# A change to a kernel

A Trainium2 kernel in Tile. Each change is traced through the code before it is run; then its result is given, and at the end why.

## The inputs

From the reference program:

~~~python
kernel_name = 'mk_conv_preact_d4_conv_nchw384_098fb3'
~~~

The reference program's inputs, by name, type and shape:

~~~text
x: float32 [8, 384, 32, 32]
L0_conv_in_proj_w: float32 [1536, 384]
L0_conv_conv_w: float32 [768, 3]
L0_conv_conv_b: float32 [768]
L0_conv_x_proj_w: float32 [56, 768]
L0_conv_dt_proj_w: float32 [768, 24]
L0_conv_dt_proj_b: float32 [768]
L0_conv_A_log: float32 [768, 16]
L0_conv_D: float32 [768]
L0_conv_out_proj_w: float32 [384, 768]
L1_conv_fft_filter: float32 [384, 8, 5]
L1_conv_w_in: float32 [384, 384]
L1_conv_w_dw: float32 [384, 1, 3, 3]
L1_conv_w_out: float32 [384, 192]
L2_conv_ln_w: float32 [384]
L2_conv_ln_b: float32 [384]
L2_conv_in_proj_w: float32 [1536, 384]
L2_conv_conv_w: float32 [768, 3]
L2_conv_conv_b: float32 [768]
L2_conv_x_proj_w: float32 [56, 768]
L2_conv_dt_proj_w: float32 [768, 24]
L2_conv_dt_proj_b: float32 [768]
L2_conv_A_log: float32 [768, 16]
L2_conv_D: float32 [768]
L2_conv_out_proj_w: float32 [384, 768]
L2_conv_mlp_w1: float32 [1536, 384]
L2_conv_mlp_b1: float32 [1536]
L2_conv_mlp_w2: float32 [384, 1536]
L2_conv_mlp_b2: float32 [384]
L3_conv_k: float32 [384, 1, 3, 3]
~~~

## The kernel

This version passes the check below.

~~~python
from collections import deque
from contextlib import ExitStack
import numpy as np
import concourse.bass as bass
import concourse.tile as tile
from concourse import mybir
from concourse._compat import with_exitstack
F32 = mybir.dt.float32
AF = mybir.ActivationFunctionType
ALU = mybir.AluOpType
PSUM = bass.MemoryType.PSUM
DRAM = bass.MemoryType.DRAM
P = 128
B, C, H, W = 8, 384, 32, 32
L = H * W
KC = C // P
DI = 2 * C
ND = DI // P
NS = 16
R = C // 16
DT0 = 2 * NS
RX = DT0 + 1 + R
T = 512
NCH = L // T
FF = 4 * C
NF = FF // P
Q96 = C // 4
PS = 8
GS = C // 32
GN_EPS = 1e-5
LN_EPS = 1e-5
E8 = 8
NSUB = 4
NQ = ND * NSUB
QUADS = [(k, s) for k in range(ND) for s in range(NSUB)]
NH = ND // 2
NEAR = [(k, m) for k in range(KC) for m in range(KC) if abs(k - m) <= 1]
AHEAD = 3
NDT = 7
NBANK = 3
SHARE = {"l0_": ((2, 2, 2, 2), (2, 2, 2, 2)), "l2_": ((2, 2, 2, 2), (2, 2, 2, 2))}
SET_EXP = "natural_log_exp_and_others"
def _flat(ap):
    return ap.rearrange("p a b -> p (a b)")
def _img(ap):
    return ap.rearrange("p (h w) -> p h w", w=W)
WAIT = "wait"
NEXT = "next"
EARLY = "early"
ROOM = {"l0_": (5.2, 3.0), "turn": (6.4, 3.0), "l2_": (6.4, 3.0)}
class Meter:
    def __init__(self, engine, work, key):
        self._engine, self._work, self._key = engine, work, key
    def __getattr__(self, name):
        call = getattr(self._engine, name)
        def counted(out_, *args, **kw):
            columns = 1
            for n in out_.shape[1:]:
                columns *= n
            self._work[self._key] += 0.1 + columns / 830
            return call(out_, *args, **kw)
        return counted
class Jobs:
    def __init__(self, work):
        self.work, self.jobs, self.needs = work, [], {}
        self.room = [0.0, 0.0]
    def add(self, kind, gen, first, last):
        self.jobs.append({"kind": kind, "gen": gen, "first": first, "last": last, "had": [], "got": None})
    def need(self, job):
        past, n = self.needs.get(job["kind"], ()), len(job["had"])
        return past[n] if n < len(past) else (1.0, 0.3)
    def piece(self, job):
        before = list(self.work)
        got = next(job["gen"], self)
        if got is WAIT:
            return False
        took = tuple(x - y for x, y in zip(self.work, before))
        job["had"].append(took)
        self.room = [x - y for x, y in zip(self.room, took)]
        job["got"] = got
        if got is self:
            self.needs[job["kind"]] = job["had"]
            self.jobs.remove(job)
        return True
    def in_order(self):
        return sorted(self.jobs, key=lambda job: job["last"])
    def begin(self, room):
        self.room = [max(min(x, y / 8), -y) + y for x, y in zip(self.room, room)]
        early = [job for job in self.in_order() if job["got"] is EARLY]
        for job in self.jobs:
            if job["got"] is NEXT:
                job["got"] = None
        if early:
            self.piece(early[0])
    def step(self, t, most=None):
        most = most and self.work[0] + most
        went = True
        while went and not (most and self.work[0] >= most):
            went = False
            for job in self.in_order():
                need = self.need(job)
                if job["got"] is None and job["first"] <= t and all(
                    y == 0 or x >= y - 0.1 for x, y in zip(self.room, need)
                ):
                    went = self.piece(job)
                    if went:
                        break
    def until(self, done):
        while not done():
            if not any(self.piece(job) for job in self.in_order()):
                raise RuntimeError("no job goes on")
@with_exitstack
def tile_conv_preact_d4(ctx: ExitStack, tc: tile.TileContext, a: dict, out: bass.AP):
    nc = tc.nc
    ctx.enter_context(tc.manual_schedule())
    const = ctx.enter_context(tc.tile_pool(name="const", bufs=1))
    dram = ctx.enter_context(tc.tile_pool(name="dram", bufs=1, space=DRAM))
    wk = ctx.enter_context(tc.tile_pool(name="wk", bufs=1))
    psg = ctx.enter_context(tc.tile_pool(name="psg", bufs=NBANK, space=PSUM))
    psa = ctx.enter_context(tc.tile_pool(name="psa", bufs=1, space=PSUM))
    psy = ctx.enter_context(tc.tile_pool(name="psy", bufs=1, space=PSUM))
    live = {"ps": 0, "dt": 0, "x": 0, "spm": False}
    work = [0.0, 0.0]
    jobs = Jobs(work)
    vector = Meter(nc.vector, work, 1)
    def mm(out_, lhsT, rhs, start=True, stop=True):
        columns = 1
        for n in rhs.shape[1:]:
            columns *= n
        work[0] += columns / 600
        nc.tensor.matmul(out_, lhsT, rhs, start=start, stop=stop)
    def ps_tile(name):
        while live["ps"] >= NBANK:
            yield WAIT
        live["ps"] += 1
        return psg.tile([P, 512], F32, tag="ps", name=name)
    def ps_done():
        live["ps"] -= 1
    def pipe(units, deep=2):
        flying = []
        units = deque(units)
        while units or flying:
            went = bool(flying)
            for f in list(flying):
                if f["stages"]:
                    f["stages"].popleft()(f["ps"])
                settle(f)
                if not f["stages"]:
                    flying.remove(f)
            if units and live["ps"] < NBANK and len(flying) < deep:
                went = True
                name, stages = units.popleft()
                live["ps"] += 1
                ps = psg.tile([P, 512], F32, tag="ps", name=name)
                stages[0](ps)
                f = {"stages": deque(stages[1:]), "ps": ps, "bank": True}
                settle(f)
                if f["stages"]:
                    flying.append(f)
            if units or flying:
                yield None if went else WAIT
    def settle(f):
        if f["bank"] and (not f["stages"] or f["stages"][0] is None):
            f["bank"] = False
            ps_done()
            if f["stages"]:
                f["stages"].popleft()
    def both(*stages):
        def run(ps):
            for stage in stages:
                stage(ps)
        return run
    act_set = {"now": None}
    def act(out_, in_, func, **kw):
        if func in (AF.Exp, AF.Ln):
            if act_set["now"] != "exp":
                nc.scalar.preload_act_table_set(SET_EXP)
                act_set["now"] = "exp"
        elif func not in (AF.Identity, AF.Copy, AF.Square, AF.Abs):
            act_set["now"] = func
        nc.scalar.activation(out_, in_, func, **kw)
    def exp_again():
        nc.scalar.preload_act_table_set(SET_EXP)
        act_set["now"] = "exp"
    def rsqrt(out_, in_, eps):
        act(out_, in_, AF.Ln, bias=eps)
        act(out_, out_, AF.Exp, scale=-0.5)
    gmat = const.tile([P, len(NEAR), P], F32, name="gmat")
    nc.sync.dma_start(gmat, a["c_group"].rearrange("q p c -> p q c"))
    sely = const.tile([P, NSUB, 32], F32, name="sely")
    nc.sync.dma_start(sely, a["c_sely"])
    selr = const.tile([P, NSUB, P], F32, name="selr")
    nc.sync.dma_start(selr, a["c_selr"])
    one_row = const.tile([RX, 1], F32, name="one_row")
    nc.sync.dma_start(one_row, a["c_one"])
    eps_gn = const.tile([P, 1], F32, name="eps_gn")
    nc.vector.memset(eps_gn, GN_EPS)
    eps_ln = const.tile([P, 1], F32, name="eps_ln")
    nc.vector.memset(eps_ln, LN_EPS)
    eye = const.tile([P, P], F32, name="eye")
    nc.sync.dma_start(eye, a["c_eye"])
    carry = const.tile([P, 4 * NQ], F32, name="carry")
    vec2 = const.tile([P, 48], F32, name="vec2")
    nc.sync.dma_start(vec2, a["l23_vec"])
    ln_w, ln_b, b1, b2 = (
        vec2[:, 0:3], vec2[:, 3:6], vec2[:, 6 : 6 + NF], vec2[:, 18:21],
    )
    dw3 = vec2[:, 21:48].rearrange("p (k t) -> p k t", t=9)
    ln_mean = const.tile([P, P], F32, name="ln_mean")
    nc.vector.memset(ln_mean, 1.0 / C)
    dAs = [psa.tile([P, T], F32, name=f"dA{j}") for j in range(4)]
    x_mid = dram.tile([B, C, L], F32, name="x_mid")
    def group_stats(block, all_read=lambda: None, between=None):
        st = wk.tile([P, KC, 2, 6], F32, tag="st", name="st", bufs=2)
        mv = wk.tile([P, KC, 2], F32, tag="mv", name="mv", bufs=2)
        for h in range(2):
            for k in range(KC):
                v, then = block(h, k)
                vector.bn_stats(st[:, k, h, :], v)
                then()
                if h == 1 and k == KC - 1:
                    all_read()
                yield between
        for k in range(KC):
            vector.bn_aggr(mv[:, k, :], _flat(st[:, k]))
        yield NEXT
        def group_mean(v):
            ps = yield from ps_tile("ps_gn")
            for m in range(KC):
                ks = [k for k, m_ in NEAR if m_ == m]
                for k in ks:
                    mm(
                        ps[:, m : m + 1],
                        gmat[:, NEAR.index((k, m)), :],
                        v[:, k, :],
                        start=k == ks[0],
                        stop=k == ks[-1],
                    )
            return ps[:, 0:KC].unsqueeze(2)
        ps = yield from group_mean(mv[:, :, 0:1])
        nmean = wk.tile([P, KC, 1], F32, tag="gnm", name="gnm", bufs=2)
        act(nmean, ps, AF.Copy, scale=-1.0)
        ps_done()
        dv = wk.tile([P, KC, 1], F32, tag="gdv", name="gdv", bufs=2)
        nc.gpsimd.tensor_add(dv, mv[:, :, 0:1], nmean)
        nc.gpsimd.tensor_mul(dv, dv, dv)
        nc.gpsimd.tensor_add(dv, dv, mv[:, :, 1:2])
        yield NEXT
        ps = yield from group_mean(dv)
        rstd = wk.tile([P, KC, 1], F32, tag="grstd", name="grstd", bufs=3)
        rsqrt(rstd, ps, eps_gn)
        ps_done()
        nbias = wk.tile([P, KC, 1], F32, tag="gnb", name="gnb", bufs=3)
        nc.gpsimd.tensor_mul(nbias, nmean, rstd)
        yield NEXT
        return rstd, nbias
    def group_norm(dst, src, k, stats):
        rstd, nbias = stats
        act(dst, src, AF.Identity, scale=rstd[:, k, :], bias=nbias[:, k, :])
    def load_rows(tile_, src, k=KC):
        nc.sync.dma_start(tile_, src.rearrange("(k p) l -> p k l", k=k))
    def load_mamba(pre):
        w = {}
        w["vec"] = wk.tile([P, ND, 4], F32, tag="w_vec", name="w_vec", bufs=2)
        nc.sync.dma_start(w["vec"], a[pre + "vec"])
        w["A"] = wk.tile([P, 4 * NQ], F32, tag="w_A", name="w_A", bufs=2)
        nc.sync.dma_start(w["A"], a[pre + "A"])
        w["in"] = wk.tile([P, KC, 2 * DI], F32, tag="w_in", name="w_in")
        for k in range(KC):
            nc.sync.dma_start(w["in"][:, k, :], a[pre + "in_proj"][k * P : (k + 1) * P, :])
        w["x"] = wk.tile([P, ND, RX], F32, tag="w_x", name="w_x")
        load_rows(w["x"], a[pre + "x_proj"], ND)
        w["dt"] = wk.tile([RX, DI], F32, tag="w_dt", name="w_dt")
        nc.sync.dma_start(w["dt"][DT0:RX, :], a[pre + "dt_proj"])
        nc.sync.dma_start(w["dt"][0:DT0, 0 : 2 * P], a["c_selbc"])
        act(w["A"], w["A"], AF.Exp)
        vector.tensor_scalar_mul(w["A"], w["A"], -1.0)
        return w
    def load_diagonal(w, pre):
        w["D"] = wk.tile([P, ND, P], F32, tag="w_D", name="w_D")
        nc.sync.dma_start(w["D"], a[pre + "D"].rearrange("d p q -> p d q"))
    def load_out(w, pre):
        w["out"] = wk.tile([P, ND, C], F32, tag="w_out", name="w_out")
        load_rows(w["out"], a[pre + "out_proj"], ND)
    def depthwise(pool, rows, todo):
        taps = [(n, t) for n in range(len(todo)) for t in range(9)]
        def diagonal(q):
            if q < len(taps):
                n, t = taps[q]
                d = pool.tile([P, rows], F32, tag="diag", name="diag", bufs=4)
                act(d[:rows], eye[:rows, :rows], AF.Copy, scale=todo[n][0][:, t : t + 1])
                return d[:rows]
        ready = deque(diagonal(q) for q in range(3))
        yield NEXT
        for q, (n, t) in enumerate(taps):
            if t == 0:
                ps = yield from ps_tile("ps_dw")
            _, window, take = todo[n]
            ready.append(diagonal(q + 3))
            mm(
                _img(ps[:rows]), ready.popleft(), window(t // 3, t % 3), start=t == 0,
                stop=t == 8,
            )
            if t == 8:
                take(ps[:rows])
                ps_done()
            if t % 3 == 2:
                yield
    def load_half(s):
        x = wk.tile([P, KC, T], F32, tag="xf", name="xf")
        load_rows(x, s["src"][s["b"], :, s["c"] * T : (s["c"] + 1) * T])
        return x
    def measure(s):
        blocks = [(h, k) for h in range(2) for k in range(KC)]
        loaded = {}
        def load(q):
            if q < len(blocks):
                h, k = blocks[q]
                x = loaded[h, k] = wk.tile([P, T], F32, tag="spm", name="xk", bufs=2)
                nc.sync.dma_start(
                    x, s["src"][s["b"], k * P : (k + 1) * P, h * T : (h + 1) * T]
                )
        live["spm"] = True
        load(0)
        load(1)
        yield NEXT
        def block(h, k):
            return loaded.pop((h, k)), lambda: load(blocks.index((h, k)) + 2)
        def all_read():
            live["spm"] = False
        s["stats"] = yield from group_stats(block, all_read, NEXT)
    def project(s, d, at):
        def run(ps):
            for k in range(KC):
                mm(
                    ps,
                    s["w"]["in"][:, k, at + d * P : at + (d + 1) * P],
                    s["xn"][:, k, :],
                    start=k == 0,
                    stop=k == KC - 1,
                )
        return run
    def gates(s, h):
        while "normed" not in s or (
            h == 0 and s["n"] > 0 and "half" not in chunks[s["n"] - 1]
        ):
            yield WAIT
        z = s["z", h] = wk.tile([P, NH, T], F32, tag="z", name="z", bufs=2)
        def evict(d):
            return lambda ps: act(z[:, d, :], ps, AF.Copy)
        yield from pipe(
            ("ps_z", [both(project(s, h * NH + d, DI), evict(d))]) for d in range(NH)
        )
        yield EARLY
        act(_flat(z), _flat(z), AF.Silu)
        exp_again()
        s["gates", h] = True
        yield
    def layer_norm(xn):
        ps = yield from ps_tile("ps_ln")
        for k in range(KC):
            mm(ps, ln_mean, xn[:, k, :], start=k == 0, stop=k == KC - 1)
        for k in range(KC):
            vector.tensor_sub(xn[:, k, :], xn[:, k, :], ps)
        ps_done()
        yield NEXT
        while live["spm"]:
            yield WAIT
        ps = yield from ps_tile("ps_lv")
        for k in range(KC):
            sq = wk.tile([P, T], F32, tag="spm", name="sq", bufs=2)
            act(sq, xn[:, k, :], AF.Square)
            mm(ps, ln_mean, sq, start=k == 0, stop=k == KC - 1)
        rsqrt(ps, ps, eps_ln)
        yield
        for k in range(KC):
            vector.scalar_tensor_tensor(
                xn[:, k, :], xn[:, k, :], ln_w[:, k : k + 1], ps, ALU.mult, ALU.mult
            )
        ps_done()
        yield NEXT
        for k in range(KC):
            act(xn[:, k, :], xn[:, k, :], AF.Identity, bias=ln_b[:, k : k + 1])
        yield NEXT
    def front(s):
        c, n = s["c"], s["n"]
        while n > 0 and ("gates", 1) not in chunks[n - 1]:
            yield WAIT
        xn = s["xn"] = load_half(s)
        if n % (B * NCH) == 0:
            layer_w[s["pre"]] = load_mamba(s["pre"])
        w = s["w"] = layer_w[s["pre"]]
        vec = w["vec"]
        yield NEXT
        for k in range(KC):
            group_norm(xn[:, k, :], xn[:, k, :], k, chunks[n - c]["stats"])
        yield NEXT
        if s["pre"] == "l2_":
            yield from layer_norm(xn)
        s["normed"] = True
        while n > 1 and "free" not in chunks[n - 2]:
            yield WAIT
        uh = s["u"] = [wk.tile([P, NH, T], F32, tag="u", name="u", bufs=4) for _ in range(2)]
        u = [uh[d // NH][:, d % NH, :] for d in range(ND)]
        if c < NCH - 1:
            s["xt"] = wk.tile([P, ND, 2], F32, tag="xt", name="xt")
        def tap(d):
            def run(ps):
                act(u[d], ps, AF.Identity, scale=vec[:, d, 2:3], bias=vec[:, d, 3:4])
                if c < NCH - 1:
                    act(s["xt"][:, d, :], ps[:, T - 2 : T], AF.Copy)
            return run
        def taps(d):
            def run(ps):
                for j in (1, 2):
                    vector.scalar_tensor_tensor(
                        u[d][:, j:T], ps[:, 0 : T - j], vec[:, d, 2 - j : 3 - j],
                        u[d][:, j:T], ALU.mult, ALU.add,
                    )
            return run
        yield from pipe(
            ("ps_in", [both(project(s, d, 0), tap(d), taps(d))]) for d in range(ND)
        )
        if c > 0:
            prev = chunks[n - 1]["xt"]
            hal = wk.tile([P, ND, 3], F32, tag="hal", name="hal")
            nc.gpsimd.tensor_mul(
                hal[:, :, 0:2], prev, vec[:, :, 0:1].to_broadcast([P, ND, 2])
            )
            nc.gpsimd.tensor_mul(hal[:, :, 2:3], prev[:, :, 1:2], vec[:, :, 1:2])
            nc.gpsimd.tensor_add(hal[:, :, 0:1], hal[:, :, 0:1], hal[:, :, 2:3])
            for h in range(2):
                nc.gpsimd.tensor_add(
                    uh[h][:, :, 0:2], uh[h][:, :, 0:2], hal[:, h * NH : (h + 1) * NH, 0:2]
                )
        yield EARLY
        for h in range(2):
            act(_flat(uh[h]), _flat(uh[h]), AF.Silu)
        exp_again()
        yield NEXT
        ps = yield from ps_tile("ps_x")
        for d in range(ND):
            mm(ps[:RX, :], w["x"][:, d, :], u[d], start=d == 0, stop=d == ND - 1)
        dbc = wk.tile([RX, T], F32, tag="dbc", name="dbc")
        act(dbc, ps[:RX, :], AF.Identity, bias=one_row)
        ps_done()
        yield NEXT
        bc = s["bc"] = wk.tile([P, 2, T], F32, tag="bc", name="bc", bufs=2)
        s["dt"], s["dud"] = {}, {}
        def spread(j):
            return both(
                lambda ps: mm(ps, w["dt"][0:DT0, j * P : (j + 1) * P], dbc[0:DT0, :]),
                lambda ps: act(bc[:, j, :], ps, AF.Copy),
            )
        def step_dt(d):
            got = {}
            def log(ps):
                mm(ps, w["dt"][DT0:RX, d * P : (d + 1) * P], dbc[DT0:RX, :])
                v = got["m"] = wk.tile([P, T], F32, tag="spm", name="spm", bufs=2)
                act(v, ps, AF.Abs)
                act(v, v, AF.Exp, scale=-1.0)
                act(v, v, AF.Ln, bias=1.0)
            def plus(ps):
                v = s["dt"][d] = wk.tile([P, T], F32, tag="dt", name="dt", bufs=NDT)
                vector.scalar_tensor_tensor(v, ps, 0.0, got["m"], ALU.max, ALU.add)
            def times_u(ps):
                v = got["du"] = wk.tile([P, T], F32, tag="du", name="du", bufs=2)
                nc.gpsimd.tensor_mul(v, s["dt"][d], u[d])
            def spill(ps):
                to = s["dud"][d] = dram.tile(
                    [NSUB * E8, 4, T], F32, tag="dud", name="dud", bufs=2 * ND
                )
                for j in range(4):
                    nc.sync.dma_start(to[:, j, :], got["du"][32 * j : 32 * (j + 1), :])
            return [both(log, plus), None, both(times_u, spill)]
        yield from pipe([("ps_bc", [spread(j)]) for j in range(2)])
        yield
        flying = []
        for d in range(ND):
            while live["dt"] >= NDT or live["spm"]:
                yield WAIT
            live["dt"] += 1
            flying.append(pipe([("ps_dt", step_dt(d))]))
            flying = [f for f in flying if next(f, f) is not f]
            yield NEXT
        while flying:
            flying = [f for f in flying if next(f, f) is not f]
            yield NEXT
    def begin(s, i):
        k, sub = QUADS[i]
        t = s["g", i] = wk.tile([P, 4, T], F32, tag="g", name="g", bufs=AHEAD + 1)
        nc.sync.dma_start(
            _flat(t),
            s["dud"][k][E8 * sub : E8 * (sub + 1)].rearrange("e j t -> e (j t)")
            .unsqueeze(0).to_broadcast([NS, E8, 4 * T]),
        )
    def times(s, i):
        for j in (0, 2):
            g = s["g", i][:, j : j + 2, :]
            nc.gpsimd.tensor_mul(
                g, g, s["bc"][:, 0, :].unsqueeze(1).to_broadcast([P, 2, T])
            )
    def decay(s, i):
        k, sub = QUADS[i]
        for j in range(4):
            rows = slice(32 * j, 32 * (j + 1))
            mm(dAs[j], selr[rows, sub, :], s["dt"][k][rows, :])
        if sub == NSUB - 1:
            live["dt"] -= 1
        for j in range(4):
            act(dAs[j], dAs[j], AF.Exp, scale=s["w"]["A"][:, 4 * i + j : 4 * i + j + 1])
    def scan(s, i):
        g = s["g", i]
        own = SHARE[s["pre"]][s["c"]][i % NSUB]
        for j in range(4):
            q = 4 * i + j
            nc.vector.tensor_tensor_scan(
                dAs[j] if j < own else g[:, j, :],
                dAs[j],
                g[:, j, :],
                0.0 if s["c"] == 0 else carry[:, q : q + 1],
                ALU.mult,
                ALU.add,
            )
            if j < own:
                if s["c"] < NCH - 1:
                    nc.vector.tensor_copy(carry[:, q : q + 1], dAs[j][:, T - 1 : T])
                nc.vector.tensor_mul(g[:, j, :], dAs[j], s["bc"][:, 1, :])
        if s["c"] < NCH - 1:
            nc.vector.tensor_copy(
                carry[:, 4 * i + own : 4 * i + 4].unsqueeze(2), g[:, own:4, T - 1 : T]
            )
        g = g[:, own:4, :]
        nc.gpsimd.tensor_mul(
            g, g, s["bc"][:, 1, :].unsqueeze(1).to_broadcast([P, 4 - own, T])
        )
    def gather(s, i):
        k, sub = QUADS[i]
        if sub == 0:
            s["y", k] = psy.tile([P, T], F32, tag="y", name="y")
        y = s["y", k]
        g = s.pop(("g", i))
        for j in range(4):
            mm(y[32 * j : 32 * (j + 1), :], sely[:, sub, :], g[:, j, :], sub == 0, False)
        if sub == NSUB - 1:
            u = s["u"][k // NH][:, k % NH, :]
            mm(y, s["w"]["D"][:, k, :], u, start=False)
            nc.vector.tensor_mul(u, y, s["z", k // NH][:, k % NH, :])
            if k == NH - 1:
                s["half"] = True
    def out_proj(s):
        while live["x"] == 3 or s["n"] > 0 and "ended" not in chunks[s["n"] - 1]:
            yield WAIT
        live["x"] += 1
        x = s["x"] = wk.tile([P, KC, T], F32, tag="x", name="x", bufs=3)
        load_rows(x, s["src"][s["b"], :, s["c"] * T : (s["c"] + 1) * T])
        last = s["pre"] == "l2_"
        if last:
            while "done" not in chunks[B * NCH - 1]:
                yield WAIT
            if p2 is None:
                open_p2()
            s["weights"] = weights()
            s["t"] = [p2.tile([P, T], F32, tag="t", name="t", bufs=3) for _ in range(KC)]
        def part(m, h):
            def run(ps):
                for d in range(h * NH, (h + 1) * NH):
                    mm(
                        ps, s["w"]["out"][:, d, m * P : (m + 1) * P],
                        s["u"][h][:, d % NH, :], start=d == 0, stop=d == ND - 1,
                    )
            return run
        def stages(m):
            if last:
                return [part(m, 0), both(part(m, 1), lambda ps: act(s["t"][m], ps, AF.Copy))]
            return [
                part(m, 0),
                both(part(m, 1), lambda ps: vector.tensor_add(x[:, m, :], ps, x[:, m, :])),
            ]
        yield from pipe(("ps_out", stages(m)) for m in range(KC))
        s["free"] = True
    def finish(s):
        yield from out_proj(s)
        t = NQ * s["n"]
        if s["n"] == B * NCH - 1:
            load_out(layer_w["l2_"], "l2_")
        if s["pre"] == "l2_":
            yield from mlp(s)
        s["ended"] = True
        if s["pre"] == "l2_":
            if s["c"] == NCH - 1:
                jobs.add("layer3", layer3(s), 0, t + 3 * NQ - 1)
        elif s["c"] == NCH - 1:
            until = 2 * NQ + 3 if s["n"] == B * NCH - 1 else 3 * NQ - 2
            jobs.add("layer1", layer1(s), 0, t + until)
    p2 = None
    ph = ExitStack()
    p1 = ph.enter_context(tc.tile_pool(name="p1", bufs=1))
    w1in = p1.tile([P, KC, C], F32, name="w1in")
    w1out = p1.tile([Q96, 2, C], F32, name="w1out")
    w1dw = p1.tile([Q96, 4, 9], F32, name="w1dw")
    dft = p1.tile([P, P], F32, name="dft")
    idft = p1.tile([P, P], F32, name="idft")
    gain = p1.tile([P, C], F32, name="gain")
    tp = p1.tile([Q96, 4, H + 2, W + 2], F32, name="tp")
    def load_layer1():
        load_rows(w1in, a["l1_w_in"])
        load_rows(w1out, a["l1_w_out"], 2)
        load_rows(w1dw, a["l1_w_dw"], 4)
        nc.sync.dma_start(dft, a["c_dft"])
        nc.sync.dma_start(idft, a["c_idft"])
        filt = p1.tile([40, C], F32, tag="tpix", name="filt", bufs=2)
        spread = p1.tile([40, P], F32, tag="tpix", name="spread", bufs=2)
        nc.sync.dma_start(filt, a["l1_filter"])
        nc.sync.dma_start(spread, a["c_spread"])
        yield
        ps = yield from ps_tile("ps_gain")
        mm(ps[:, :C], spread, filt)
        yield
        vector.tensor_copy(gain, ps[:, :C])
        ps_done()
        nc.gpsimd.memset(tp.rearrange("p k h w -> p (k h w)"), 0.0)
        yield
    def patch_pair(xl, hb, pp):
        got = {}
        def pixels(ps):
            for k in range(KC):
                mm(ps[:, :C], xl[:, k, pp, :], w1in[:, k, :], start=k == 0, stop=k == KC - 1)
            got["t"] = p1.tile([P, C], F32, tag="tpix", name="tpix", bufs=2)
            act(got["t"], ps[:, :C], AF.Copy)
        def frequencies(ps):
            mm(ps[:, :C], dft, got["t"])
        def filtered(ps):
            vector.tensor_mul(got["t"], ps[:, :C], gain)
        def back(ps):
            for j in range(4):
                mm(
                    ps[:Q96, j * P : (j + 1) * P], got["t"][:, j * Q96 : (j + 1) * Q96], idft
                )
            for j in range(4):
                act(
                    tp[:, j, 1 + PS * hb : 1 + PS * (hb + 1),
                       1 + 2 * PS * pp : 1 + 2 * PS * (pp + 1)],
                    ps[:Q96, j * P : (j + 1) * P].rearrange("p (h w) -> p h w", w=2 * PS),
                    AF.Copy,
                )
        return pixels, both(frequencies, filtered), back
    def layer1(s):
        b = s["b"]
        x = [chunks[s["n"] - 1]["x"], s["x"]]
        gn = yield from group_stats(lambda h, k: (x[h][:, k, :], lambda: None))
        for hb in range(H // PS):
            xl = p1.tile([P, KC, 2, P], F32, tag="xl", name="xl")
            for k in range(KC):
                group_norm(
                    xl[:, k].rearrange("p g (h w) -> p h g w", w=2 * PS),
                    x[hb // 2][:, k, hb % 2 * 256 : (hb % 2 + 1) * 256].rearrange(
                        "p (h g w) -> p h g w", g=2, w=2 * PS
                    ),
                    k,
                    gn,
                )
            yield NEXT
            for stages in zip(*(patch_pair(xl, hb, pp) for pp in range(2))):
                yield from pipe(("ps_t", [stage]) for stage in stages)
                yield NEXT
        for hf in range(2):
            gate = p1.tile([Q96, 2, 512], F32, tag="acc", name="gate")
            def some(j):
                def window(dy, dx):
                    return tp[:, j, 16 * hf + dy : 16 * hf + dy + 16, dx : dx + W]
                def take(ps):
                    if j < 2:
                        act(gate[:, j, :], ps, AF.Copy)
                    else:
                        vector.tensor_mul(gate[:, j - 2, :], ps, gate[:, j - 2, :])
                return w1dw[:, j, :], window, take
            yield from depthwise(p1, Q96, [some(j) for j in range(2)])
            yield EARLY
            act(_flat(gate), _flat(gate), AF.Gelu)
            exp_again()
            yield from depthwise(p1, Q96, [some(j) for j in range(2, 4)])
            yield NEXT
            def outward(m):
                def run(ps):
                    for j in range(2):
                        mm(
                            ps, w1out[:, j, m * P : (m + 1) * P], gate[:, j, :],
                            start=j == 0, stop=j == 1,
                        )
                xc = x[hf][:, m, :]
                return [both(run, lambda ps: vector.tensor_add(xc, ps, xc))]
            yield from pipe(("ps_o1", outward(m)) for m in range(KC))
            yield
            rows = slice(hf * 512, (hf + 1) * 512)
            nc.sync.dma_start(x_mid[b, :, rows].rearrange("(k p) l -> p k l", p=P), x[hf])
        live["x"] -= NCH
        s["done"] = True
    TH = T // 2
    NFH = NF // 2
    xp = None
    def open_p2():
        nonlocal p2, xp
        ph.close()
        p2 = ph.enter_context(tc.tile_pool(name="p2", bufs=1))
        xp = p2.tile([P, H + 2, W + 2], F32, name="xp")
        nc.gpsimd.memset(_flat(xp), 0.0)
    def weights():
        parts = [a["l2_mlp_w1"][f : f + 2].rearrange("f p k q -> p f k q") for f in range(0, NF, 2)]
        parts += [
            a["l2_mlp_w2"][m][:, g * NFH : (g + 1) * NFH, :]
            for m in range(KC)
            for g in range(2)
        ]
        parts = deque(parts + parts)
        loaded = deque()
        def more():
            if parts:
                w = p2.tile([P, NFH, P], F32, tag="mw", name="mw", bufs=4)
                part = parts.popleft()
                to = w if len(part.shape) == 3 else w.rearrange("p (f k) q -> p f k q", f=2)
                nc.sync.dma_start(to, part)
                loaded.append(w)
        for _ in range(4):
            more()
        return loaded, more
    def mlp(s):
        x = s["x"]
        loaded, more = s["weights"]
        first = True
        def take():
            nonlocal first
            if not first:
                more()
            first = False
            return loaded.popleft()
        for half in range(2):
            cols = slice(half * TH, (half + 1) * TH)
            h1 = p2.tile([P, NF, TH], F32, tag="h1", name="h1")
            def up(f):
                def run(q):
                    def run_q(ps):
                        if q == 0:
                            now[0] = take()
                        cols_q = slice(q * TH, (q + 1) * TH)
                        for k in range(KC):
                            mm(
                                ps[:, cols_q], now[0][:, q * KC + k, :],
                                s["t"][k][:, cols], start=k == 0, stop=k == KC - 1,
                            )
                        act(
                            h1[:, f + q, :], ps[:, cols_q], AF.Identity,
                            bias=b1[:, f + q : f + q + 1],
                        )
                    return run_q
                now = [None]
                return [run(0), run(1)]
            yield from pipe([("ps_up", up(f)) for f in range(0, NF, 2)], deep=1)
            yield EARLY
            for q in range(2):
                part = _flat(h1[:, q * NFH : (q + 1) * NFH, :])
                act(part, part, AF.Gelu)
            exp_again()
            yield NEXT
            def down(m):
                def sum_up(g, third):
                    def run(ps):
                        if third == 0:
                            now[0] = take()
                        for f in range(third * KC, (third + 1) * KC):
                            mm(
                                ps[:, :TH], now[0][:, f, :], h1[:, g * NFH + f, :],
                                start=g == 0 and f == 0, stop=g == 1 and f == NFH - 1,
                            )
                    return run
                now = [None]
                def add(ps):
                    xc = x[:, m, cols]
                    vector.scalar_tensor_tensor(
                        xc, ps[:, :TH], b2[:, m : m + 1], xc, ALU.add, ALU.add
                    )
                return [sum_up(0, 0), sum_up(0, 1), sum_up(1, 0), both(sum_up(1, 1), add)]
            yield from pipe([("ps_dn", down(m)) for m in range(KC)], deep=1)
    def layer3(s):
        b = s["b"]
        x = [chunks[s["n"] - 1]["x"], s["x"]]
        gn = yield from group_stats(lambda h, k: (x[h][:, k, :], lambda: None))
        for k in range(KC):
            for h in range(2):
                group_norm(
                    xp[:, 1 + 16 * h : 17 + 16 * h, 1 : W + 1], _img(x[h][:, k, :]), k, gn
                )
            for hf in range(2):
                rows = slice(hf * 512, (hf + 1) * 512)
                def window(dy, dx):
                    return xp[:, 16 * hf + dy : 16 * hf + dy + 16, dx : dx + W]
                def take(ps):
                    acc = p2.tile([P, T], F32, tag="acc", name="acc")
                    vector.tensor_add(acc, ps, x[hf][:, k, :])
                    nc.sync.dma_start(out[b, k * P : (k + 1) * P, rows], acc)
                yield from depthwise(p2, P, [(dw3[:, k, :], window, take)])
        live["x"] -= NCH
    layer_w = {}
    chunks = [
        {"pre": pre, "src": src, "b": b, "c": c, "n": (q * B + b) * NCH + c}
        for q, (pre, src) in enumerate((("l0_", a["x"]), ("l2_", x_mid)))
        for b in range(B)
        for c in range(NCH)
    ]
    steps = [(s, i) for s in chunks for i in range(NQ)]
    total = len(steps)
    jobs.add("measure", measure(chunks[0]), 0, 0)
    jobs.add("front0", front(chunks[0]), 0, 0)
    jobs.add("gates", gates(chunks[0], 0), 0, 1)
    jobs.add("load", load_layer1(), 0, 2)
    jobs.until(lambda: ("gates", 0) in chunks[0])
    load_diagonal(layer_w["l0_"], "l0_")
    jobs.until(lambda: not jobs.jobs)
    load_out(layer_w["l0_"], "l0_")
    for t in range(AHEAD):
        begin(*steps[t])
    times(*steps[0])
    decay(*steps[0])
    for t in range(total):
        s, i = steps[t]
        n = s["n"]
        later = chunks[n + 1] if n + 1 < len(chunks) else None
        if i == 0:
            jobs.add("gates", gates(s, 1), t + 1, t + 8)
            if s["c"] == 0 and n + NCH < len(chunks):
                jobs.add("measure", measure(chunks[n + NCH]), t, t + NQ + 4)
            if later:
                jobs.add("front%d" % (later["pre"] == "l2_"), front(later), t + 3, t + 14)
                jobs.add("gates", gates(later, 0), t + 13, t + NQ + 2)
        if i == 3 and n == B * NCH:
            load_diagonal(s["w"], s["pre"])
        if i % (NH * NSUB) == NSUB:
            jobs.until(lambda: ("gates", i // (NH * NSUB)) in s)
        if t + 1 < total:
            times(*steps[t + 1])
        scan(s, i)
        jobs.begin(ROOM["turn" if n == B * NCH else s["pre"]])
        jobs.step(t, 2.0)
        if t > 0:
            p, q = steps[t - 1]
            gather(p, q)
            if q == NQ - 1:
                end = 10 if p["pre"] == "l0_" else 23 if p["c"] == 0 else 16
                jobs.add("end%d" % (p["pre"] == "l2_"), finish(p), t + 1, t + end)
        if t + AHEAD < total:
            p, q = steps[t + AHEAD]
            jobs.until(lambda: p.get("dud", {}).get(QUADS[q][0]))
            begin(p, q)
        jobs.step(t)
        if t + 1 < total:
            decay(*steps[t + 1])
    gather(*steps[-1])
    jobs.add("end1", finish(steps[-1][0]), 0, total)
    jobs.until(lambda: not jobs.jobs)
    ph.close()
def _constants():
    ch = np.arange(C) // GS
    group = (ch[:, None] == ch[None, :]) / GS
    y, x = np.meshgrid(np.arange(PS), np.arange(PS), indexing="ij")
    rows, spread = [], []
    for l in range(PS // 2 + 1):
        for k in range(PS):
            phase = 2 * np.pi * (k * y + l * x) / PS
            own = l in (0, PS // 2)
            if own and k in (0, PS // 2):
                basis = [np.cos(phase) / PS]
            elif own and k > PS // 2:
                continue
            else:
                basis = [np.sqrt(2) * f(phase) / PS for f in (np.cos, np.sin)]
            e = np.zeros((PS, PS // 2 + 1))
            e[k, l] += 0.5 if own else 1.0
            e[-k % PS if own else k, l] += 0.5 if own else 0.0
            for v in basis:
                rows.append(v)
                spread.append(e.reshape(-1))
    basis = np.stack(rows)
    both = np.zeros((2, PS * PS, PS, 2, PS))
    for i in range(2):
        both[i, :, :, i, :] = basis
    both = both.reshape(P, P)
    spread = np.concatenate([np.stack(spread)] * 2)
    selbc = np.zeros((DT0, 2, NS, E8))
    sely = np.zeros((NS, E8, NSUB, 32))
    selr = np.zeros((4, NSUB, E8, NSUB, NS, E8))
    for n in range(NS):
        for j in range(2):
            selbc[j * NS + n, j, n, :] = 1.0
        for e in range(E8):
            for s in range(NSUB):
                sely[n, e, s, E8 * s + e] = 1.0
                selr[:, s, e, s, n, e] = 1.0
    one = np.zeros((RX, 1))
    one[DT0] = 1.0
    f = np.float32
    return {
        "c_group": np.stack(
            [group[k * P : (k + 1) * P, m * P : (m + 1) * P] for k, m in NEAR]
        ).astype(f),
        "c_dft": np.ascontiguousarray(both.T).astype(f),
        "c_idft": both.astype(f),
        "c_spread": np.ascontiguousarray(spread.T).astype(f),
        "c_selbc": selbc.reshape(DT0, 2 * P).astype(f),
        "c_sely": sely.reshape(P, NSUB, 32).astype(f),
        "c_selr": selr.reshape(P, NSUB, P).astype(f),
        "c_one": one.astype(f),
        "c_eye": np.eye(P, dtype=f),
    }
def _blocks(v, p=P):
    v = v.reshape(-1, p, v.shape[1] if v.ndim > 1 else 1)
    return np.ascontiguousarray(v.transpose(1, 0, 2))
def kernel(**inputs):
    import concourse.bacc as bacc
    from concourse.bass_utils import run_bass_kernel_spmd
    g = {k: np.asarray(v) for k, v in inputs.items()}
    def t(v):
        return np.ascontiguousarray(v.T)
    arrays = {"x": np.ascontiguousarray(g["x"].reshape(B, C, L))}
    for n, pre in (("l0_", "L0_conv_"), ("l2_", "L2_conv_")):
        for m in ("in_proj", "out_proj"):
            arrays[n + m] = t(g[f"{pre}{m}_w"])
        xw = g[f"{pre}x_proj_w"]
        arrays[n + "x_proj"] = t(np.concatenate([xw[R:], np.zeros((1, DI), xw.dtype), xw[:R]]))
        arrays[n + "dt_proj"] = np.concatenate(
            [g[f"{pre}dt_proj_b"].reshape(1, DI), t(g[f"{pre}dt_proj_w"])]
        )
        arrays[n + "vec"] = np.concatenate(
            [_blocks(g[pre + m]) for m in ("conv_w", "conv_b")], axis=2
        )
        arrays[n + "D"] = np.stack([np.diag(v) for v in g[pre + "D"].reshape(ND, P)])
        arrays[n + "A"] = np.ascontiguousarray(
            g[pre + "A_log"].reshape(ND, 4, NSUB, E8, NS).transpose(4, 3, 0, 2, 1)
        ).reshape(P, 4 * NQ)
    arrays["l1_w_in"] = t(g["L1_conv_w_in"])
    arrays["l1_w_out"] = t(g["L1_conv_w_out"])
    arrays["l1_w_dw"] = np.ascontiguousarray(g["L1_conv_w_dw"].reshape(C, 9))
    arrays["l1_filter"] = t(g["L1_conv_fft_filter"].reshape(C, 40))
    arrays["l2_mlp_w1"] = np.ascontiguousarray(
        g["L2_conv_mlp_w1"].reshape(NF, P, KC, P).transpose(0, 3, 2, 1)
    )
    arrays["l2_mlp_w2"] = np.ascontiguousarray(
        g["L2_conv_mlp_w2"].reshape(KC, P, NF, P).transpose(0, 3, 2, 1)
    )
    arrays["l23_vec"] = np.concatenate(
        [
            _blocks(v).reshape(P, -1)
            for v in (
                g["L2_conv_ln_w"],
                g["L2_conv_ln_b"],
                g["L2_conv_mlp_b1"],
                g["L2_conv_mlp_b2"],
                g["L3_conv_k"].reshape(C, 9),
            )
        ],
        axis=1,
    )
    arrays.update(_constants())
    nc = bacc.Bacc("TRN2", target_bir_lowering=False, num_devices=1)
    aps = {
        k: nc.dram_tensor(f"in_{k}", v.shape, mybir.dt.from_np(v.dtype), kind="ExternalInput").ap()
        for k, v in arrays.items()
    }
    out = nc.dram_tensor("out_0", (B, C, L), F32, kind="ExternalOutput").ap()
    with tile.TileContext(nc) as tc:
        tile_conv_preact_d4(tc, aps, out)
    r = run_bass_kernel_spmd(nc, [{f"in_{k}": v for k, v in arrays.items()}], core_ids=[0])
    return r.results[0]["out_0"].reshape(B, C, H, W)
~~~

## The check

Each version is built for the chip and then run in the instruction-level simulator with its race detector on. The run must end, and the outputs must be finite and agree with the reference within bounds. A version can fail by a data race, a semaphore race, a deadlock, NaN or inf, wrong values, a read of memory that it has not written, or a refusal by the build. The simulator fills memory that was never written with NaN and refuses most reads of bytes that still belong to an earlier tile. Tile gives a tile its slot at its first write; tiles of one tag take their slots in the order in which the code first writes them, while other ready work may be reordered; a deadlock over slots is found when the kernel is built. The race detector takes semaphore waits and drains, with what follows from them, as order. Queue order serves between TensorE's matmuls and transposes, except in the row-tile case below; on another engine it does not order a compute instruction's write after an earlier compute instruction's read, whatever the distance. It also counts as data races, when nothing orders them, two engines on one PSUM bank and 32-partition quadrant, reads included; two matmuls from different row tiles of one tiling mode into one bank and quadrant; and two Pool instructions in which different Q7 cores both read or both write the same 16 partitions, the cores being counted from each operand's start partition. A wait on an engine's compute instruction covers its earlier compute instructions. Most reads of SBUF or PSUM bytes last written under another tensor's name are refused, padding included.

## Change 1, to the kernel above

~~~diff
--- before.py
+++ after.py
@@ -47,7 +47,7 @@
 WAIT = "wait"
 NEXT = "next"
 EARLY = "early"
-ROOM = {"l0_": (5.2, 3.0), "turn": (6.4, 3.0), "l2_": (6.4, 3.0)}
+ROOM = {"l0_": (5.2, 2.4), "turn": (6.5, 2.4), "l2_": (6.5, 2.4)}
 class Meter:
     def __init__(self, engine, work, key):
         self._engine, self._work, self._key = engine, work, key
@@ -100,14 +100,15 @@
             for job in self.in_order():
                 need = self.need(job)
                 if job["got"] is None and job["first"] <= t and all(
-                    y == 0 or x >= y - 0.1 for x, y in zip(self.room, need)
+                    y == 0 or x >= y - 0.8 for x, y in zip(self.room, need)
                 ):
                     went = self.piece(job)
                     if went:
                         break
-    def until(self, done):
+    def until(self, done, kind=None):
         while not done():
-            if not any(self.piece(job) for job in self.in_order()):
+            late = [job for job in self.in_order() if job["kind"] == kind]
+            if not any(self.piece(job) for job in late + self.in_order()):
                 raise RuntimeError("no job goes on")
 @with_exitstack
 def tile_conv_preact_d4(ctx: ExitStack, tc: tile.TileContext, a: dict, out: bass.AP):
@@ -119,7 +120,7 @@
     psg = ctx.enter_context(tc.tile_pool(name="psg", bufs=NBANK, space=PSUM))
     psa = ctx.enter_context(tc.tile_pool(name="psa", bufs=1, space=PSUM))
     psy = ctx.enter_context(tc.tile_pool(name="psy", bufs=1, space=PSUM))
-    live = {"ps": 0, "dt": 0, "x": 0, "spm": False}
+    live = {"ps": 0, "dt": 0, "x": 0, "spm": 0}
     work = [0.0, 0.0]
     jobs = Jobs(work)
     vector = Meter(nc.vector, work, 1)
@@ -217,10 +218,11 @@
             for k in range(KC):
                 v, then = block(h, k)
                 vector.bn_stats(st[:, k, h, :], v)
+                work[1] += 0.6
                 then()
                 if h == 1 and k == KC - 1:
                     all_read()
-                yield between
+                yield between if (h * KC + k) % 2 else None
         for k in range(KC):
             vector.bn_aggr(mv[:, k, :], _flat(st[:, k]))
         yield NEXT
@@ -320,14 +322,16 @@
                 nc.sync.dma_start(
                     x, s["src"][s["b"], k * P : (k + 1) * P, h * T : (h + 1) * T]
                 )
-        live["spm"] = True
+        while live["spm"]:
+            yield WAIT
+        live["spm"] = 2
         load(0)
         load(1)
         yield NEXT
         def block(h, k):
             return loaded.pop((h, k)), lambda: load(blocks.index((h, k)) + 2)
         def all_read():
-            live["spm"] = False
+            live["spm"] = 0
         s["stats"] = yield from group_stats(block, all_read, NEXT)
     def project(s, d, at):
         def run(ps):
@@ -384,7 +388,7 @@
         yield NEXT
     def front(s):
         c, n = s["c"], s["n"]
-        while n > 0 and ("gates", 1) not in chunks[n - 1]:
+        while n > 0 and ("gates", 1) not in chunks[n - 1] or "stats" not in chunks[n - c]:
             yield WAIT
         xn = s["xn"] = load_half(s)
         if n % (B * NCH) == 0:
@@ -438,6 +442,8 @@
             act(_flat(uh[h]), _flat(uh[h]), AF.Silu)
         exp_again()
         yield NEXT
+        while n > 0 and "spread" not in chunks[n - 1]:
+            yield WAIT
         ps = yield from ps_tile("ps_x")
         for d in range(ND):
             mm(ps[:RX, :], w["x"][:, d, :], u[d], start=d == 0, stop=d == ND - 1)
@@ -486,6 +492,7 @@
         while flying:
             flying = [f for f in flying if next(f, f) is not f]
             yield NEXT
+        s["spread"] = True
     def begin(s, i):
         k, sub = QUADS[i]
         t = s["g", i] = wk.tile([P, 4, T], F32, tag="g", name="g", bufs=AHEAD + 1)
@@ -579,8 +586,8 @@
             ]
         yield from pipe(("ps_out", stages(m)) for m in range(KC))
         s["free"] = True
+        jobs.add("end%d" % last, finish(s), 0, NQ * (s["n"] + 1) + 18)
     def finish(s):
-        yield from out_proj(s)
         t = NQ * s["n"]
         if s["n"] == B * NCH - 1:
             load_out(layer_w["l2_"], "l2_")
@@ -589,10 +596,9 @@
         s["ended"] = True
         if s["pre"] == "l2_":
             if s["c"] == NCH - 1:
-                jobs.add("layer3", layer3(s), 0, t + 3 * NQ - 1)
+                jobs.add("layer3", layer3(s), 0, t + 2 * NQ + 14)
         elif s["c"] == NCH - 1:
-            until = 2 * NQ + 3 if s["n"] == B * NCH - 1 else 3 * NQ - 2
-            jobs.add("layer1", layer1(s), 0, t + until)
+            jobs.add("layer1", layer1(s), 0, t + NQ + 8)
     p2 = None
     ph = ExitStack()
     p1 = ph.enter_context(tc.tile_pool(name="p1", bufs=1))
@@ -826,16 +832,17 @@
         n = s["n"]
         later = chunks[n + 1] if n + 1 < len(chunks) else None
         if i == 0:
-            jobs.add("gates", gates(s, 1), t + 1, t + 8)
-            if s["c"] == 0 and n + NCH < len(chunks):
-                jobs.add("measure", measure(chunks[n + NCH]), t, t + NQ + 4)
+            jobs.add("gates1", gates(s, 1), t + 1, t + 4)
             if later:
-                jobs.add("front%d" % (later["pre"] == "l2_"), front(later), t + 3, t + 14)
-                jobs.add("gates", gates(later, 0), t + 13, t + NQ + 2)
+                jobs.add("front%d" % (later["pre"] == "l2_"), front(later), t + 2, t + 6)
+                jobs.add("gates0", gates(later, 0), t + 13, t + NQ - 3)
+        if i == 11 and s["c"] == 0 and n + NCH < len(chunks):
+            jobs.add("measure", measure(chunks[n + NCH]), t, t + 1)
         if i == 3 and n == B * NCH:
             load_diagonal(s["w"], s["pre"])
         if i % (NH * NSUB) == NSUB:
-            jobs.until(lambda: ("gates", i // (NH * NSUB)) in s)
+            h = i // (NH * NSUB)
+            jobs.until(lambda: ("gates", h) in s, "gates%d" % h)
         if t + 1 < total:
             times(*steps[t + 1])
         scan(s, i)
@@ -845,17 +852,18 @@
             p, q = steps[t - 1]
             gather(p, q)
             if q == NQ - 1:
-                end = 10 if p["pre"] == "l0_" else 23 if p["c"] == 0 else 16
-                jobs.add("end%d" % (p["pre"] == "l2_"), finish(p), t + 1, t + end)
+                jobs.add("out%d" % (p["pre"] == "l2_"), out_proj(p), t + 1, t + 3)
         if t + AHEAD < total:
             p, q = steps[t + AHEAD]
-            jobs.until(lambda: p.get("dud", {}).get(QUADS[q][0]))
+            jobs.until(
+                lambda: p.get("dud", {}).get(QUADS[q][0]), "front%d" % (p["pre"] == "l2_")
+            )
             begin(p, q)
         jobs.step(t)
         if t + 1 < total:
             decay(*steps[t + 1])
     gather(*steps[-1])
-    jobs.add("end1", finish(steps[-1][0]), 0, total)
+    jobs.add("out1", out_proj(steps[-1][0]), 0, total)
     jobs.until(lambda: not jobs.jobs)
     ph.close()
 def _constants():
~~~

### Trace

1. The diff in order.
- `ROOM` and the `-0.8` slack alter only when a job's pieces are emitted.
- `until` gains `kind`, and jobs of that kind are tried first.
- `live["spm"]` becomes 0 or 2. `measure` waits for 0 before claiming.
- `group_stats` adds 0.6 to the work count and passes `between` after every second block only.
- `front` also waits for `"stats"`, and later for `"spread"` of the previous chunk. `"spread"` is set at its end.
- `finish` is split off `out_proj`, which adds it as a job.
- Deadlines move, `measure` is added at i=11, and the kinds become `gates0`/`gates1` and `out0`/`out1`.
- No shape, slice, dtype, engine or tile size changes, so operand legality and space are as before. What can break is emission order against slot lifetimes.

2. `finish` without its first line. Is it still a generator? `yield from mlp(s)` remains in the body, so yes. For l0 the first `next` runs to the end, sets `"ended"` and returns the sentinel. `piece` then removes the job and returns True. `jobs.add` runs inside `next` of `out_proj`, while `in_order()` is a sorted copy, so no list is changed under iteration. The name `last` in `"end%d" % last` is the bool set in `out_proj`, giving 0 or 1.

3. `until(done, kind)`. `late + self.in_order()` is a list, and `any` stops at the first piece that went. A waiting late job is tried twice, harmlessly. No job can be stepped after its removal in the same pass, since a removal returns True and ends `any`.

4. The `x` slots (tag `"x"`, bufs=3). Layer 1 of one batch holds 2, and `out_proj` of the next c=0 chunk takes the third. The next `out_proj` sees `live["x"] == 3` and waits until layer 1 runs `live["x"] -= NCH`. Can that close a cycle? `front(n)` needs `"free"` of n-2, hence `out_proj(n-2)`, hence `layer1`, which needs only banks. `until` falls through to it, so no cycle closes.

5. `t`, `mw` and `h1` in p2. `out_proj(n)` writes `s["t"]` and preloads 4 `mw` tiles. It first waits for `"ended" not in chunks[s["n"] - 1]`, and the separated `mlp(n-1)` sets `"ended"` only after its last read. So the new gap between `"free"` and the MLP exposes no tile. `open_p2` still sits behind `"done" not in chunks[B * NCH - 1]`, so p1 is idle when closed. `load_out` for l2 is emitted in `finish` of chunk 15, after its `out_proj` and before that of 16.

6. Could two fronts now overlap? `front(n+1)` starts at t+2 once `gates1(n)` is in.
- `xf` (1 buffer): the last reader is `gates`. Gates 0 of chunk n is due at NQ-3 of the previous chunk and gates 1 at t+4, so gates 0 is served first; its matmuls precede its EARLY.
- `u` (4 buffers): guarded by `"free"` of n-2.
- `dbc` (1 buffer): the new wait `"spread" not in chunks[n - 1]` stands before the matmul group and the dbc write.
- `bc` (2 buffers): the last use for n-1 is in the scan of its last step, before `front(n+1)` is even added.
- `xt` (1 buffer): the c=1 front reads it before its own dt stage, and the next c=0 front writes it after its load and norm. An overlapped older front is already past that read.

7. `load_mamba("l2_")` in `front(16)` writes `w_dt` (bufs=1) before the spread wait. Could `front(15)` still owe a matmul on the old tile? `front(15)` is added at step 336 with deadline 342. Its dt pieces need a `live["dt"]` slot: six are live for chunk 14, so d=0 fits. Each later one follows a release; d=5 comes after the decay of quad 19, at i=18. `measure(16)` holds spm for about four steps from i=11. The pieces then run one per step, ending near i=20 to 22. `front(16)` may start only at step 362 (i=2 of chunk 15) and after `gates1(15)`. The older front precedes it in `in_order`. The margin is several steps but is not enforced by a flag.

8. The spm tag (bufs=2). `measure` loads two tiles, then one more per `bn_stats`, so 2 slots stay held until `all_read`. `log` and `plus` are in one stage, so `m` is dead when a piece ends. Likewise `sq` lives within one piece. So `measure` can claim both slots between pieces. The new `while live["spm"]` stops two measures from interleaving.

9. Is there a gap between check and use? In `front` the check precedes `pipe`, which may hold off with all three banks taken and start `log` later without a check. `layer_norm` checks and then may wait in `ps_tile`. The fault needs 3 banks held while `measure` starts, at i≥11. Holders across yields are `out_proj` (1) and `depthwise` (1); gates and patch stages release at once, and the MLP holds 1. `out_proj` is due at t+3, ahead of `front` at t+6. An estimate for l0 is about 58 units of PE work per chunk, plus 100 per batch for layer 1, against 250 per two chunks. So `out_proj` ends well before i=11. In l2 the load is about 147 against 156 per chunk; slippage is possible, but an MLP plus a depthwise make only 2 banks. It is not shown to happen.

10. Statistics tags. `grstd` and `gnb` (3): one for the current batch until `front(c=1)` norms, one for the next, one for layer 1 or 3. Measuring later reduces overlap. `st`, `mv`, `gnm`, `gdv` (2): one measure plus one layer job. Only one layer job can exist by the x count.

11. Does `front` have `"stats"` in time? The measure for n+2 is added at step 11 of chunk n, and `front(n+2)` is added at chunk n+1. The explicit wait covers lateness. In the prologue `measure` and `front0` both have deadline 0; the sort is stable and `until` passes over a waiting front.

12. Reads of `x_mid`: `measure(16)` at chunk 14 reads batch 0, written by layer 1 many chunks earlier. `measure(30)` at chunk 28 reads batch 7, written before `out_proj(16)` went on. No unwritten DRAM is read.

13. The z slots (2). `gates1` has first t+1, and the gather of quad 23 of the previous chunk is emitted at t, so its reads precede. `gates0` waits for `"half"`. The `dud` tiles are bounded by the 7 dt slots and by spread order.

14. PSUM ordering. Tiles and their accesses are unchanged and `live["ps"]` still counts 3. A bank is handed on only after its readers are emitted, and Tile adds the waits. The Trainium skill states that two engines on one bank and quadrant collide; here each bank's tile passes through tracked dependencies.

15. Weighing. Nothing is certain to fail. The riskiest new overlap is a second front beside an unfinished one, closed for `dbc` by `while n > 0 and "spread" not in chunks[n - 1]`. What remains is a schedule-dependent slot deadlock, from `w_dt` at the turn or from spm with full banks. The counts speak against both. The forecast is a pass.

Verdict before the run: it passes the check (chance of passing: 80 in 100).

### Result

The version passed the check. It also gave the right result on a Trainium2 chip.

## Why change 1 passed

A near version deadlocked:

~~~text
DeadlockException: Deadlock detected!
Tile dbc_4341 (needed by I-4342, InstActivation from kernel.py::187) is waiting for a slot of tag 'dbc' (without tag= or offset=, a tile's tag is its name) of pool 'wk' (bufs=1); all of that tag's slots are held by dbc_4022.
If the tiles on a line above must be live at the same time, raise bufs= for their tag or give some of them another tag.
  line 982, in kernel: with tile.TileContext(nc) as tc:
~~~

From that version to this one (the hunks that bear on the fault; 8 others are left out):

~~~diff
--- before.py
+++ after.py
@@ -447,4 +443,6 @@
         exp_again()
         yield NEXT
+        while n > 0 and "spread" not in chunks[n - 1]:
+            yield WAIT
         ps = yield from ps_tile("ps_x")
         for d in range(ND):
@@ -495,4 +493,5 @@
             flying = [f for f in flying if next(f, f) is not f]
             yield NEXT
+        s["spread"] = True
     def begin(s, i):
         k, sub = QUADS[i]
@@ -831,13 +830,13 @@
     for t in range(total):
         s, i = steps[t]
-        n = s["n"]; CUR[0]=(n,i); jobs.cur=t
+        n = s["n"]
         later = chunks[n + 1] if n + 1 < len(chunks) else None
         if i == 0:
             jobs.add("gates1", gates(s, 1), t + 1, t + 4)
-            if s["c"] == 0 and n + NCH < len(chunks):
-                jobs.add("measure", measure(chunks[n + NCH]), t, t + NQ + 4)
             if later:
                 jobs.add("front%d" % (later["pre"] == "l2_"), front(later), t + 2, t + 6)
                 jobs.add("gates0", gates(later, 0), t + 13, t + NQ - 3)
+        if i == 11 and s["c"] == 0 and n + NCH < len(chunks):
+            jobs.add("measure", measure(chunks[n + NCH]), t, t + 1)
         if i == 3 and n == B * NCH:
             load_diagonal(s["w"], s["pre"])
~~~

The easiest break is the single-buffered `dbc`. `front` writes it once, but its readers come out later, piece by piece: each `log` does `mm(ps, w["dt"][DT0:RX, ...], dbc[DT0:RX, :])`. An older front can return WAIT at `while live["dt"] >= NDT or live["spm"]`. The job loop then tries the next job, so the deadlines do not stop a newer front from overtaking.

The change adds the next front earlier (`t + 2, t + 6`). It closes the gap with `while n > 0 and "spread" not in chunks[n - 1]` ahead of `ps_x` and the new `dbc`. `s["spread"] = True` follows the older front's last dt stage, so every old reader is already emitted.

The near version has the early start without those lines. Its build stopped with `dbc_4341`, needed by an InstActivation, waiting while `dbc_4022` held the only slot. Likely that activation is `act(dbc, ...)` of the newer front, with the older front's `log` matmuls still to be written behind it. Its different `measure` timing may have set up the overtaking, but only the flag forbids it.

The rule, tiles of a tag first written in code order with bufs=1, comes from the check and the message. The earlier passing kernel has no flag; there the later starts (`t + 3, t + 14`) likely kept the fronts apart.

The trace in hindsight. Step 6 decided it: it names `dbc`, its one buffer and the `"spread"` wait.

Step 8 is false in "one more per `bn_stats`, so 2 slots stay held until `all_read`". There are 6 blocks and `load` does nothing past index 5, so only the first four `bn_stats` bring a load; after the fifth, one loaded tile is unread.

Step 7's "about four steps" and one piece per step were guesses, as was step 9's view that three banks are not held when `measure` starts. The build's success settles that neither `w_dt` nor spm deadlocks in this schedule; no flag enforces either margin. Step 9's list of bank holders is also incomplete. `layer_norm` yields between `rsqrt(ps, ps, eps_ln)` and `ps_done()`, so in l2 `ps_lv` is a further bank held across a yield, and with an MLP and a depthwise it makes 3. `load_layer1` holds `ps_gain` across a yield too, in the prologue. The PE figures of step 9 (58, 100, 147, 156) recount to about 58, 99, 148 and 156, close enough for its argument.

To carry over. When jobs that emit code are started earlier or can be skipped while waiting, check for each bufs=1 tile that the newer job's first write waits on a flag set after the older job's last reader is emitted; a deadline order is not such a flag.
